# A change to a kernel

A Trainium2 kernel in Tile for eight cores. Each change is traced through the code before it is run; then its result is given, and at the end why.

## The inputs

From the reference program:

~~~python
kernel_name = 'mk_xattn_seq_d1_seqx_r2_543892'
~~~

The reference program's inputs, by name, type and shape, before any split over the cores:

~~~text
x: bfloat16 [2, 1024, 640]
ctx_768: bfloat16 [2, 2048, 384]
L0_xattn_Wq: bfloat16 [640, 640]
L0_xattn_Wk: bfloat16 [384, 640]
L0_xattn_Wv: bfloat16 [384, 640]
L0_xattn_Wq_ca: bfloat16 [4, 640]
L0_xattn_Wk_ca: bfloat16 [384, 640]
L0_xattn_Wv_ca: bfloat16 [384, 640]
L0_xattn_Wout: bfloat16 [640, 640]
L0_xattn_b_out: bfloat16 [640]
~~~

## The kernel

This version passes the check below.

~~~python
from contextlib import ExitStack
import ml_dtypes
import numpy as np
from concourse import bass, mybir
from concourse.libnrt import (
    PhysicalAddress,
    get_dma_mask_from_physical,
    logical_to_physical_core_id,
)
BF = mybir.dt.bfloat16
F32 = mybir.dt.float32
AF = mybir.ActivationFunctionType
ALU = mybir.AluOpType
AX = mybir.AxisListType
POOL = mybir.EngineType.Pool
SHIFT = 48.0
U = 99
NK = 2044
ISC = 80.0 ** -0.5
def input_shard_spec():
    return {
        "x": ("core_a", None, None),
        "ctx_768": ("core_a", None, None),
        "L0_xattn_Wk": (None, ("core_b", "hbm")),
        "L0_xattn_Wv": (None, ("core_b", "hbm")),
    }
def _consts():
    hd = np.arange(640)
    m = (hd[:, None] // 80 == np.arange(8)[None, :]).astype(np.float32)
    mask_hd = m.reshape(5, 128, 8).transpose(1, 0, 2).reshape(128, 40)
    p = np.arange(128)
    mask_g = ((p[:, None] % 32) // 4 == np.arange(8)[None, :]).astype(np.float32)
    rep = np.zeros((128, 128), np.float32)
    rep[:4] = p[None, :] % 4 == np.arange(4)[:, None]
    ident = np.eye(128, dtype=np.float32)
    cst = np.concatenate([ident, rep, mask_hd, mask_g], axis=1).astype(ml_dtypes.bfloat16)
    idx = np.linspace(0, 383, 1024).astype(np.int64)
    e = np.zeros((4, U, 256), np.float32)
    for j in range(4):
        for r in range(256):
            e[j, idx[256 * j + r] - 95 * j, r] = 1.0
    return cst, e.astype(ml_dtypes.bfloat16)
def _peer(arm, rank):
    chip = arm.logical - arm.logical % 8
    phys = logical_to_physical_core_id(chip + rank, arm.node_id_4)
    pa = PhysicalAddress.from_phys(phys, node_id=arm.node_id_4)
    mask = get_dma_mask_from_physical(int(arm) % 128, phys)
    return pa, mask
CH = ((0, 128), (128, 64), (192, 32), (224, 32))
OFF = (0, 0, 0, 32)
NC = len(CH)
def kernel(tc, ins, outs):
    nc = tc.nc
    out = outs[0]
    x = ins["x"][0]
    ctx = ins["ctx_768"][0]
    Wq, Wk, Wv = ins["L0_xattn_Wq"], ins["L0_xattn_Wk"], ins["L0_xattn_Wv"]
    Wqca, Wkca, Wvca = ins["L0_xattn_Wq_ca"], ins["L0_xattn_Wk_ca"], ins["L0_xattn_Wv_ca"]
    Wout, bout = ins["L0_xattn_Wout"], ins["L0_xattn_b_out"]
    cst_np, e_np = _consts()
    cst_d = nc.inline_tensor(cst_np, name="cst_tab")
    e_d = nc.inline_tensor(e_np, name="e_tab")
    groups = [list(range(8))]
    ENG = {
        mybir.EngineType.PE, mybir.EngineType.Activation, mybir.EngineType.DVE,
        mybir.EngineType.SP, mybir.EngineType.Pool,
    }
    with (
        tc.tile_pool(name="w", bufs=1) as wp,
        tc.tile_pool(name="pt", bufs=4) as ptp,
        tc.tile_pool(name="tmp", bufs=2) as tp,
        tc.tile_pool(name="ps", bufs=2, space=bass.MemoryType.PSUM) as ps,
        tc.tile_pool(name="po", bufs=2, space=bass.MemoryType.PSUM) as po,
        tc.tile_pool(name="pm", bufs=2, space=bass.MemoryType.PSUM) as pm,
        tc.manual_schedule(engines=ENG),
    ):
        def w(name, shape, dt=BF):
            return wp.tile(shape, dt, name=name)
        cst = w("cst", [128, 304])
        ident = cst[:, 0:128]
        rep = cst[0:4, 128:256]
        mhd = cst[:, 256:296].rearrange("p (k h) -> p k h", h=8)
        mg = cst[:, 296:304]
        wqca = w("wqca", [4, 640])
        wql = w("wql", [128, 5, 160])
        wkv = w("wkv", [128, 3, 2, 160])
        wqf = w("wqf", [128, 5, 640])
        wkca = w("wkca", [128, 3, 640])
        wvca = w("wvca", [128, 3, 640])
        wo = w("wo", [128, 5, 640])
        xT = w("xT", [128, 5, 1024])
        cT = w("cT", [128, 3, 2048])
        xa = w("xa", [128, 8, 8, 81])
        ca4 = w("ca4", [4, U])
        esel = w("esel", [U, 256])
        KVn = w("KVn", [128, 2, 16, 2, 128])
        QT = w("QT", [80, 2, 4, 256])
        KT = w("KT", [128, 16, 2, 128])
        P1 = w("P1", [128, 8, 800 + 32])
        warm = w("warm", [128, 512])
        def stile():
            return ps.tile([128, 2, 512], F32, name="s")
        def otile():
            return po.tile([128, 512], F32, name="o")
        def mtile():
            return pm.tile([128, 512], F32, name="m")
        flip = [0]
        def stt():
            flip[0] ^= 1
            return otile() if flip[0] else mtile()
        kq = lambda t: t.rearrange("(k p) n -> p k n", p=128)
        Vt = lambda kt, h, kk: KVn[:kk, 1, kt, h, 0:81]
        nc.vector.memset(warm[:], 0.0)
        jP = nc.gpsimd.partition_id() % 4
        nc.gpsimd.dma_start(out=ca4[:], in_=ctx[NK:NK + 4, bass.ds(jP * 95, U)])
        nc.gpsimd.dma_start(out=cst[:], in_=cst_d[:, :])
        nc.gpsimd.dma_start(out=wqca[:], in_=Wqca[:, :])
        jA = nc.scalar.partition_id() % 4
        nc.scalar.dma_start(out=wql[:], in_=kq(Wq[:, :])[:, :, bass.ds(jA * 160, 160)])
        for i in range(4):
            nc.sync.dma_start_transpose(out=xT[:, :, i * 256:(i + 1) * 256], in_=x[i * 256:(i + 1) * 256, :])
        def ld_ctx(eng, i):
            eng.dma_start_transpose(out=cT[:, :, i * 512:(i + 1) * 512], in_=ctx[i * 512:(i + 1) * 512, :])
        nc.scalar.dma_start(out=wkv[:, :, 0, :], in_=kq(Wk[:, :]))
        nc.scalar.dma_start(out=wkv[:, :, 1, :], in_=kq(Wv[:, :]))
        for i in range(4):
            ld_ctx(nc.sync, i)
        nc.vector.memset(KVn[:, 1, :, :, 80:81], 1.0)
        nc.gpsimd.memset(KVn[:, 0, 4:16, :, 80:128], 0.0)
        nc.gpsimd.memset(P1[:, :, 792:832], 0.0)
        nc.gpsimd.memset(xa[:, :, :, 80:81], 1.0)
        outr0 = w("outr0", [128, 8, 640])
        outrb = w("outrb", [128, 8, 640])
        outr = [outr0[:], outrb[0:64], outrb[64:96], outrb[96:128]]
        for q in (outr0, outrb):
            nc.gpsimd.memset(q[:].rearrange("p r n -> p (r n)").bitcast(F32), 0.0)
        mw = mtile()
        for i in range(9):
            nc.tensor.matmul(mw[:], lhsT=warm[:, 0:128], rhs=warm[:], start=True, stop=True)
        def q_piece(i):
            m = stt()
            for h in range(2):
                for k in range(5):
                    nc.tensor.matmul(
                        m[:80, h * 256:h * 256 + 256], lhsT=wql[:, k, h * 80:h * 80 + 80],
                        rhs=xT[:, k, i * 256:(i + 1) * 256], start=k == 0, stop=k == 4,
                    )
            nc.vector.tensor_copy(
                out=QT[:, :, i, :], in_=m[:80, :].rearrange("p (h q) -> p h q", h=2)
            )
        q_piece(0)
        q_piece(1)
        wbd = w("wbd", [128, 5, 8, 4])
        t0 = pm.tile([128, 5, 4], BF, name="m")
        for k in range(5):
            nc.tensor.transpose(t0[:, k, :], wqca[:, k * 128:(k + 1) * 128], ident[0:4, 0:4])
        nc.vector.tensor_tensor(
            wbd[:], t0[:].unsqueeze(2).broadcast_to([128, 5, 8, 4]),
            mhd.unsqueeze(3).broadcast_to([128, 5, 8, 4]), op=ALU.mult,
        )
        cab = w("cab", [128, 8, U])
        m = mtile()
        nc.tensor.matmul(m[:, 0:U], lhsT=rep, rhs=ca4[:], start=True, stop=True)
        nc.vector.tensor_tensor(
            cab[:], m[:, 0:U].unsqueeze(1).broadcast_to([128, 8, U]),
            mg.unsqueeze(2).broadcast_to([128, 8, U]), op=ALU.mult,
        )
        q_piece(2)
        q_piece(3)
        G = w("G", [128, 256])
        m = mtile()
        for k in range(5):
            for i in range(4):
                nc.tensor.matmul(
                    m[32 * i:32 * i + 32, 0:256], lhsT=wbd[:, k, :, :].rearrange("p h t -> p (h t)"),
                    rhs=xT[:, k, i * 256:(i + 1) * 256], start=k == 0, stop=k == 4,
                    tile_position=(0, 32 * i),
                )
        nc.vector.tensor_copy(out=G[:], in_=m[:, 0:256])
        def b_scores(sub, n):
            st = [stile() for _ in range(2)]
            for i in range(4):
                nc.tensor.matmul(
                    st[i // 2][:, i % 2, 0:4 * U], lhsT=G[32 * i:32 * i + 32, sub * 128:sub * 128 + 128],
                    rhs=cab[32 * i:32 * i + 32, 4 * n:4 * n + 4, :].rearrange("p h u -> p (h u)"),
                    start=True, stop=True, tile_position=(32 * i, 0),
                )
            for g in range(2):
                nc.scalar.activation(
                    out=P1[:, 4 * g:4 * g + 4, :].rearrange("p (i s) f -> p i s f", s=2)[
                        :, :, sub, 4 * n * U:4 * n * U + 4 * U],
                    in_=st[g][:, :, 0:4 * U], func=AF.Exp, scale=ISC,
                )
        def k_direct(h):
            m = stt()
            for k in range(3):
                nc.tensor.matmul(
                    m[:80, :], lhsT=wkv[:, k, 0, h * 80:h * 80 + 80], rhs=cT[:, k, 0:512],
                    start=k == 0, stop=k == 2,
                )
            nc.vector.tensor_copy(out=KT[:80, 0:4, h, :], in_=m[:80, :].rearrange("p (k q) -> p k q", k=4))
        def v_pair(kt):
            m = stt()
            for i in range(2):
                for k in range(3):
                    nc.tensor.matmul(
                        m[:, i * 160:i * 160 + 160], lhsT=cT[:, k, (kt + i) * 128:(kt + i + 1) * 128],
                        rhs=wkv[:, k, 1, :], start=k == 0, stop=k == 2,
                    )
            nc.vector.tensor_copy(
                out=KVn[:, 1, kt:kt + 2, :, 0:80], in_=m[:, 0:320].rearrange("p (k h d) -> p k h d", k=2, h=2)
            )
        def kv_tile(kt):
            m = stt() if kt < 12 else mtile()
            for k in range(3):
                nc.tensor.matmul(
                    m[:, 0:320], lhsT=cT[:, k, kt * 128:(kt + 1) * 128],
                    rhs=wkv[:, k, :, :].rearrange("p a n -> p (a n)"), start=k == 0, stop=k == 2,
                )
            nc.vector.tensor_copy(
                out=KVn[:, :, kt, :, 0:80], in_=m[:, 0:320].rearrange("p (a h d) -> p a h d", a=2, h=2)
            )
        def kt_tr(n):
            nc.sync.dma_start_transpose(
                out=KT[:, 4 * n:4 * n + 4, :, :].rearrange("p k h q -> p (k h) q"),
                in_=KVn[:, 0, 4 * n:4 * n + 4, :, :].rearrange("p k h d -> p (k h d)"),
            )
        b_scores(0, 0)
        k_direct(0)
        k_direct(1)
        b_scores(0, 1)
        v_pair(0)
        v_pair(2)
        b_scores(1, 0)
        for kt in range(4, 8):
            kv_tile(kt)
        kt_tr(1)
        b_scores(1, 1)
        for kt in range(8, 12):
            kv_tile(kt)
        kt_tr(2)
        car = w("car", [128, 3, 8, 4])
        nc.gpsimd.tensor_copy(out=car[:], in_=cT[:, :, NK:NK + 4].unsqueeze(2).broadcast_to([128, 3, 8, 4]))
        xn = w("xn", [128, 8, 640])
        for g in range(2):
            nc.gpsimd.dma_start(
                out=xn[:, 4 * g:4 * g + 4, :],
                in_=x[g * 512:(g + 1) * 512, :].rearrange("(k p) n -> p k n", p=128),
            )
        for g in range(8):
            nc.gpsimd.tensor_copy(out=xa[:, g, :, 0:80], in_=xn[:, g, :].rearrange("p (h d) -> p h d", d=80))
        nc.gpsimd.dma_start(out=esel[:], in_=e_d[bass.ds(jP, 1), :, :].rearrange("a u r -> (a u) r"))
        xb0 = w("xb0", [128, 640], F32)
        xb1 = w("xb1", [128, 2, 320], F32)
        xo0 = w("xo0", [128, 640])
        xo1 = w("xo1", [128, 2, 320])
        br0 = w("br0", [128, 640])
        br1 = w("br1", [128, 320])
        brow = bout[:].rearrange("(o n) -> o n", o=1)
        nc.gpsimd.dma_start(out=xo0[:], in_=x[bass.ds(jP * 256, 128), :])
        nc.gpsimd.dma_start(out=br0[:], in_=brow.broadcast_to([128, 640]))
        for n in range(2):
            nc.gpsimd.dma_start(
                out=xo1[64 * n:64 * n + 64, :, :],
                in_=x[bass.ds(jP * 256 + 128, 128), n * 320:n * 320 + 320].rearrange("(c p) n -> p c n", p=64),
            )
            nc.gpsimd.dma_start(
                out=br1[64 * n:64 * n + 64, :], in_=brow[:, n * 320:n * 320 + 320].broadcast_to([64, 320])
            )
        nc.gpsimd.tensor_tensor(xb0[:], xo0[:], br0[:], op=ALU.add)
        nc.gpsimd.tensor_tensor(xb1[:], xo1[:], br1[:].unsqueeze(1).broadcast_to([128, 2, 320]), op=ALU.add)
        v2bd = w("v2bd", [32, 8, 80])
        p2e = w("p2e", [32, 256])
        c1 = w("c1", [128, 8, 80])
        r1 = w("r1", [128, 8, 1], F32)
        c1T = w("c1T", [128, 5, U])
        q2T = w("q2T", [128, 5, U])
        k2bd = w("k2bd", [128, 5, 8, 4])
        fill = []
        def b_av(n):
            o = mtile()
            o4 = o[:, 0:324].rearrange("p (h d) -> p h d", d=81)
            for h in range(4):
                def one(h=h):
                    for kt in range(8):
                        hh = 4 * n + h
                        nc.tensor.matmul(
                            o4[:, h, :], lhsT=P1[:, kt, hh * U:hh * U + 128], rhs=xa[:, kt, hh, :],
                            start=kt == 0, stop=kt == 7,
                        )
                yield one
            def ev():
                nc.vector.reciprocal(r1[:U, 4 * n:4 * n + 4, :], o4[:U, :, 80:81])
                nc.vector.tensor_tensor(
                    c1[:U, 4 * n:4 * n + 4, :], o4[:U, :, 0:80],
                    r1[:U, 4 * n:4 * n + 4, :].broadcast_to([U, 4, 80]), op=ALU.mult,
                )
            ev()
        def b_late():
            yield from b_av(0)
            yield from b_av(1)
            def k2():
                o = mtile()
                o5 = o[:, 0:20].rearrange("p (m u) -> p m u", u=4)
                for m in range(5):
                    for k in range(3):
                        nc.tensor.matmul(
                            o5[:, m, :], lhsT=wkca[:, k, m * 128:(m + 1) * 128], rhs=cT[:, k, NK:NK + 4],
                            start=k == 0, stop=k == 2,
                        )
                nc.vector.tensor_tensor(
                    k2bd[:], o5.unsqueeze(2).broadcast_to([128, 5, 8, 4]),
                    mhd.unsqueeze(3).broadcast_to([128, 5, 8, 4]), op=ALU.mult,
                )
            yield k2
            def v2(n):
                o = mtile()
                for k in range(3):
                    nc.tensor.matmul(
                        o[:32, 0:320], lhsT=car[:, k, :, :].rearrange("p h t -> p (h t)"),
                        rhs=wvca[:, k, n * 320:(n + 1) * 320], start=k == 0, stop=k == 2,
                    )
                nc.vector.tensor_tensor(
                    v2bd[:, 4 * n:4 * n + 4, :], o[:32, 0:320].rearrange("p (h d) -> p h d", d=80),
                    mg[:32, 4 * n:4 * n + 4].unsqueeze(2).broadcast_to([32, 4, 80]), op=ALU.mult,
                )
            yield lambda: v2(0)
            yield lambda: v2(1)
            def tr():
                c1f = c1[:U].rearrange("p h d -> p (h d)")
                t1 = pm.tile([128, 5, 100], BF, name="m")
                for k in range(5):
                    nc.tensor.transpose(t1[:, k, 0:U], c1f[:, k * 128:(k + 1) * 128], ident[:U, :U])
                nc.vector.tensor_copy(out=c1T[:], in_=t1[:, :, 0:U])
            yield tr
            o = mtile()
            o5 = o[:, 0:5 * U].rearrange("p (m u) -> p m u", u=U)
            for m in range(5):
                def q2(m=m):
                    for k in range(5):
                        nc.tensor.matmul(
                            o5[:, m, :], lhsT=wqf[:, k, m * 128:(m + 1) * 128], rhs=c1T[:, k, :],
                            start=k == 0, stop=k == 4,
                        )
                yield q2
            nc.vector.tensor_copy(out=q2T[:], in_=o5)
            def sc2():
                o = mtile()
                for m in range(5):
                    nc.tensor.matmul(
                        o[:U, 0:32], lhsT=q2T[:, m, :], rhs=k2bd[:, m, :, :].rearrange("p h t -> p (h t)"),
                        start=m == 0, stop=m == 4,
                    )
                sc = o[:U, 0:32].rearrange("p (h t) -> p h t", t=4)
                mx = w("mx", [U, 8, 1], F32)
                nc.vector.reduce_max(mx[:], sc, axis=AX.X)
                d2 = w("d2", [U, 8, 4], F32)
                nc.vector.tensor_tensor(d2[:], sc, mx[:].broadcast_to([U, 8, 4]), op=ALU.subtract)
                nc.scalar.activation(out=d2[:], in_=d2[:], func=AF.Exp, scale=ISC)
                sm = w("sm", [U, 8, 1], F32)
                nc.vector.reduce_sum(sm[:], d2[:], axis=AX.X)
                nc.vector.reciprocal(sm[:], sm[:])
                p2 = w("p2", [U, 8, 4])
                nc.vector.tensor_tensor(p2[:], d2[:], sm[:].broadcast_to([U, 8, 4]), op=ALU.mult)
                return p2
            box = []
            yield lambda: box.append(sc2())
            def ex():
                o = mtile()
                nc.tensor.matmul(
                    o[:32, 0:256], lhsT=box[0][:].rearrange("p h t -> p (h t)"), rhs=esel[:], start=True, stop=True
                )
                nc.vector.tensor_copy(out=p2e[:], in_=o[:32, 0:256])
            yield ex
        ngrp = [nr * 4 // 128 for lo, nr in CH]
        hsn = [w(f"hsn{c}", [128, ngrp[c], 160]) for c in range(NC)]
        hsr = [w(f"hsr{c}", [CH[c][1], 4, 160]) for c in range(NC)]
        def send_hs(cc, c):
            nr = CH[c][1]
            g = 128 // nr
            for arm in tc.SwitchCoreId([POOL], n=256):
                r = arm.logical % 8
                b0, jj = r - r % 4, r % 4
                for d in range(4):
                    pa, mask = _peer(arm, b0 + d)
                    cc.remote_dma(
                        hsr[c][:, jj, :], hsn[c][nr * (d % g):nr * (d % g) + nr, d // g, :], remote_sem=cc.sems[c],
                        pid=pa.pnc, routing_id=pa.rid, dma_engine_mask=mask,
                    )
        def wait_hs(cc, c):
            for arm in tc.SwitchCoreId([POOL], n=256):
                r = arm.logical % 8
                tot = sum(bin(_peer(arm, r - r % 4 + q)[1]).count("1") for q in range(4))
                cc.wait_inc(cc.sems[c], tot, acquire=[hsr[c][:]])
        def send_res(cc, c, res):
            nr = CH[c][1]
            for arm in tc.SwitchCoreId([POOL], n=256):
                r = arm.logical % 8
                pa, mask = _peer(arm, 0)
                if c == 0:
                    parts = [(outr[c][:, r, :], res[:])]
                else:
                    parts = [
                        (outr[c][:, r, n * 320:n * 320 + 320], res[64 * n + OFF[c]:64 * n + OFF[c] + nr, :])
                        for n in range(2)
                    ]
                for dst, src in parts:
                    cc.remote_dma(
                        dst, src, remote_sem=cc.sems[NC + c],
                        pid=pa.pnc, routing_id=pa.rid, dma_engine_mask=mask,
                    )
        def store(cc, c):
            for arm in tc.SwitchCoreId([POOL], n=256):
                if arm.logical % 8 == 0:
                    tot = sum(bin(_peer(arm, q)[1]).count("1") for q in range(8)) * (1 if c == 0 else 2)
                    cc.wait_inc(cc.sems[NC + c], tot, acquire=[outr[c]])
            lo, nr = CH[c]
            ov = out[:, :, :].rearrange("b (d q) n -> q (b d) n", d=4)[lo:lo + nr]
            nst = 4 if c == 0 else 1
            for q in range(nst):
                k = 8 // nst
                nc.sync.dma_start(out=ov[:, q * k:q * k + k, :], in_=outr[c][:, q * k:q * k + k, :])
        def out_proj(cc, c):
            lo, nr = CH[c]
            hr = hsr[c][:].rearrange("p j n -> p (j n)")
            v2f = v2bd[:].rearrange("p h d -> p (h d)")
            hT = w(f"hT{c}", [128, 5, nr])
            res = w(f"res{c}", [128, 640 if c == 0 else 320])
            def trs(a, b):
                mt = mtile()
                for m in range(a, b):
                    oo = mt[:, (m - a) * nr:(m - a) * nr + nr]
                    nc.tensor.matmul(oo, lhsT=hr[:, m * 128:(m + 1) * 128], rhs=ident[:nr, :nr], start=True, stop=False)
                    nc.tensor.matmul(
                        oo, lhsT=v2f[:, m * 128:(m + 1) * 128], rhs=p2e[:, lo:lo + nr], start=False, stop=True,
                    )
                nc.vector.tensor_copy(
                    out=hT[:, a:b, :].rearrange("p m q -> p (m q)"), in_=mt[:, 0:(b - a) * nr]
                )
            if c == 0:
                yield lambda: trs(0, 4)
                yield lambda: trs(4, 5)
                for n in range(2):
                    def mm(n=n):
                        mt = mtile()
                        for k in range(5):
                            nc.tensor.matmul(
                                mt[:, 0:320], lhsT=hT[:, k, :], rhs=wo[:, k, n * 320:(n + 1) * 320],
                                start=k == 0, stop=k == 4,
                            )
                        nc.vector.tensor_tensor(
                            res[:, n * 320:(n + 1) * 320], mt[:, 0:320], xb0[:, n * 320:(n + 1) * 320], op=ALU.add
                        )
                    yield mm
            else:
                yield lambda: trs(0, 5)
                def mm():
                    mt = mtile()
                    for k in range(5):
                        for n in range(2):
                            nc.tensor.matmul(
                                mt[64 * n + OFF[c]:64 * n + OFF[c] + nr, 0:320], lhsT=hT[:, k, :],
                                rhs=wo[:, k, n * 320:(n + 1) * 320], start=k == 0, stop=k == 4,
                                tile_position=(0, 64 * n + OFF[c]),
                            )
                    for n in range(1 if nr == 64 else 2):
                        sl = slice(0, 128) if nr == 64 else slice(64 * n + OFF[c], 64 * n + OFF[c] + nr)
                        nc.vector.tensor_tensor(
                            res[sl, :], mt[sl, 0:320], xb1[sl, min(c - 1, 1), :], op=ALU.add
                        )
                yield mm
            yield lambda: send_res(cc, c, res)
        steps = [(c, i) for c, (lo, nr) in enumerate(CH) for i in range(16 * nr // 128)]
        NS = len(steps)
        acc = {}
        def scores(i):
            c, t = steps[i]
            lo, nr = CH[c]
            kp = 128 // nr
            s = stile()
            sf = s[:].rearrange("p a n -> p (a n)")
            for a in range(kp):
                for h in range(2):
                    o0 = (a * 2 + h) * 4 * nr
                    nc.tensor.matmul(
                        sf[:, o0:o0 + 4 * nr], lhsT=KT[0:80, kp * t + a, h, :], rhs=QT[:, h, :, lo:lo + nr],
                        start=True, stop=True,
                    )
            P = ptp.tile([128, 1024], BF, name="P")
            nc.scalar.activation(out=P[:], in_=sf, func=AF.Exp, scale=ISC, bias=-SHIFT)
            return P
        def av(i, P):
            c, t = steps[i]
            nr = CH[c][1]
            kp = 128 // nr
            ng = ngrp[c]
            if t == 0:
                if c == 0:
                    acc[c] = [otile()[:, 0:324].rearrange("p (g e) -> p g e", e=81) for h in range(2)]
                else:
                    o = otile()[:, 0:2 * ng * 81].rearrange("p (h g e) -> p h g e", h=2, e=81)
                    acc[c] = o
            for a in range(kp):
                kt = kp * t + a
                kk = 128 if kt < 15 else 124
                for h in range(2):
                    for g in range(ng):
                        o0 = (a * 2 + h) * 4 * nr + g * 128
                        o = acc[c][h][:, g, :] if c == 0 else acc[c][:, h, g, :]
                        nc.tensor.matmul(
                            o, lhsT=P[:kk, o0:o0 + 128], rhs=Vt(kt, h, kk),
                            start=kt == 0 and g == 0 and (h == 0 or c == 0), stop=kt == 15, skip_group_check=True,
                        )
        def evac(c):
            ng = ngrp[c]
            hv = hsn[c][:].rearrange("p g (h d) -> p h g d", h=2)
            rc = w(f"rc{c}", [128, 2, ng, 1], F32)
            for h in range(2 if c == 0 else 1):
                sl = slice(h, h + 1) if c == 0 else slice(0, 2)
                o = acc[c][h].unsqueeze(1) if c == 0 else acc[c]
                nc.vector.reciprocal(rc[:, sl], o[:, :, :, 80:81])
                nc.vector.tensor_tensor(
                    hv[:, sl], o[:, :, :, 0:80], rc[:, sl].broadcast_to([128, 1 if c == 0 else 2, ng, 80]),
                    op=ALU.mult,
                )
        def kv3():
            for kt in range(12, 16):
                yield lambda kt=kt: kv_tile(kt)
            kt_tr(3)
            nc.sync.dma_start(out=wkca[:], in_=kq(Wkca[:, :]))
            nc.sync.dma_start(out=wvca[:], in_=kq(Wvca[:, :]))
            nc.sync.dma_start(out=wqf[:], in_=kq(Wq[:, :]))
            nc.sync.dma_start(out=wo[:], in_=kq(Wout[:, :]))
        def pull(g):
            for f in g:
                f()
                return True
            return False
        def drain(g):
            while pull(g):
                pass
        gb = b_late()
        kg = kv3()
        fillers = [(0, 960, kg)] * 4 + [(4, 0, kg)]
        fillers += [(5, 648, gb)] * 8 + [(11, 200, gb)] + [(11, 960, gb)] * 2 + [(13, 495, gb)]
        fillers += [(14, 495, gb)] * 5 + [(16, 200, gb), (18, 256, gb)]
        with ExitStack() as es:
            cc = None
            og = {}
            Ps = {0: scores(0), 1: scores(1)}
            for i in range(NS):
                c, t = steps[i]
                if i == 5:
                    cc = es.enter_context(tc.collective(
                        replica_groups=groups, shared_outs=[*[q[:] for q in hsr], *outr], sems=2 * NC
                    ))
                    og = {q: out_proj(cc, q) for q in range(NC)}
                if i + 2 < NS:
                    Ps[i + 2] = scores(i + 2)
                av(i, Ps.pop(i))
                if t == 16 * CH[c][1] // 128 - 1:
                    evac(c)
                    send_hs(cc, c)
                used = 0
                while fillers and used < 900 and fillers[0][0] <= i:
                    e, k, g = fillers.pop(0)
                    pull(g)
                    used += k
                if i == 18:
                    drain(gb)
                    wait_hs(cc, 0)
                if 19 <= i <= 22:
                    pull(og[0])
                    if i == 22:
                        drain(og[0])
                if i == 25:
                    store(cc, 0)
                if i == 26:
                    wait_hs(cc, 1)
                if 27 <= i <= 28:
                    pull(og[1])
                    if i == 28:
                        drain(og[1])
                if i == 30:
                    wait_hs(cc, 2)
                    pull(og[2])
                if i == 31:
                    store(cc, 1)
            drain(og[2])
            wait_hs(cc, 3)
            drain(og[3])
            store(cc, 2)
            store(cc, 3)
~~~

## The check

Each version is built for the chip and then run in the instruction-level simulator with its race detector on. The run must end, and the outputs must be finite and agree with the reference within bounds. A version can fail by a data race, a semaphore race, a deadlock, NaN or inf, wrong values, a read of memory that it has not written, or a refusal by the build. The simulator fills memory that was never written with NaN and refuses most reads of bytes that still belong to an earlier tile. Tile gives a tile its slot at its first write; tiles of one tag take their slots in the order in which the code first writes them, while other ready work may be reordered; a deadlock over slots is found when the kernel is built.

## Change 1, to the kernel above

~~~diff
--- before.py
+++ after.py
@@ -94,7 +94,7 @@
         ca4 = w("ca4", [4, U])
         esel = w("esel", [U, 256])
         KVn = w("KVn", [128, 2, 16, 2, 128])
-        QT = w("QT", [80, 2, 4, 256])
+        QT = w("QT", [128, 2, 4, 256])
         KT = w("KT", [128, 16, 2, 128])
         P1 = w("P1", [128, 8, 800 + 32])
         warm = w("warm", [128, 512])
@@ -111,6 +111,8 @@
         kq = lambda t: t.rearrange("(k p) n -> p k n", p=128)
         Vt = lambda kt, h, kk: KVn[:kk, 1, kt, h, 0:81]
         nc.vector.memset(warm[:], 0.0)
+        nc.vector.memset(QT[64:128].rearrange("p h d q -> p (h d q)").bitcast(F32), 0.0)
+        nc.vector.memset(KT[64:128, 0:4].rearrange("p k h q -> p (k h q)").bitcast(F32), 0.0)
         jP = nc.gpsimd.partition_id() % 4
         nc.gpsimd.dma_start(out=ca4[:], in_=ctx[NK:NK + 4, bass.ds(jP * 95, U)])
         nc.gpsimd.dma_start(out=cst[:], in_=cst_d[:, :])
@@ -132,6 +134,9 @@
         outr0 = w("outr0", [128, 8, 640])
         outrb = w("outrb", [128, 8, 640])
         outr = [outr0[:], outrb[0:64], outrb[64:96], outrb[96:128]]
+        hTs = [w(f"hT{c}", [128, 5, max(nr, 64)]) for c, (lo, nr) in enumerate(CH)]
+        for c in (2, 3):
+            nc.gpsimd.memset(hTs[c][:].rearrange("p k q -> p (k q)").bitcast(F32), 0.0)
         for q in (outr0, outrb):
             nc.gpsimd.memset(q[:].rearrange("p r n -> p (r n)").bitcast(F32), 0.0)
         mw = mtile()
@@ -146,7 +151,7 @@
                         rhs=xT[:, k, i * 256:(i + 1) * 256], start=k == 0, stop=k == 4,
                     )
             nc.vector.tensor_copy(
-                out=QT[:, :, i, :], in_=m[:80, :].rearrange("p (h q) -> p h q", h=2)
+                out=QT[:80, :, i, :], in_=m[:80, :].rearrange("p (h q) -> p h q", h=2)
             )
         q_piece(0)
         q_piece(1)
@@ -211,7 +216,7 @@
                 out=KVn[:, 1, kt:kt + 2, :, 0:80], in_=m[:, 0:320].rearrange("p (k h d) -> p k h d", k=2, h=2)
             )
         def kv_tile(kt):
-            m = stt() if kt < 12 else mtile()
+            m = stt() if kt < 8 else mtile()
             for k in range(3):
                 nc.tensor.matmul(
                     m[:, 0:320], lhsT=cT[:, k, kt * 128:(kt + 1) * 128],
@@ -232,13 +237,11 @@
         v_pair(0)
         v_pair(2)
         b_scores(1, 0)
-        for kt in range(4, 8):
+        for kt in range(4, 7):
             kv_tile(kt)
+        b_scores(1, 1)
+        kv_tile(7)
         kt_tr(1)
-        b_scores(1, 1)
-        for kt in range(8, 12):
-            kv_tile(kt)
-        kt_tr(2)
         car = w("car", [128, 3, 8, 4])
         nc.gpsimd.tensor_copy(out=car[:], in_=cT[:, :, NK:NK + 4].unsqueeze(2).broadcast_to([128, 3, 8, 4]))
         xn = w("xn", [128, 8, 640])
@@ -424,7 +427,8 @@
             lo, nr = CH[c]
             hr = hsr[c][:].rearrange("p j n -> p (j n)")
             v2f = v2bd[:].rearrange("p h d -> p (h d)")
-            hT = w(f"hT{c}", [128, 5, nr])
+            hT = hTs[c]
+            of = OFF[c]
             res = w(f"res{c}", [128, 640 if c == 0 else 320])
             def trs(a, b):
                 mt = mtile()
@@ -435,7 +439,7 @@
                         oo, lhsT=v2f[:, m * 128:(m + 1) * 128], rhs=p2e[:, lo:lo + nr], start=False, stop=True,
                     )
                 nc.vector.tensor_copy(
-                    out=hT[:, a:b, :].rearrange("p m q -> p (m q)"), in_=mt[:, 0:(b - a) * nr]
+                    out=hT[:, a:b, of:of + nr], in_=mt[:, 0:(b - a) * nr].rearrange("p (m q) -> p m q", q=nr)
                 )
             if c == 0:
                 yield lambda: trs(0, 4)
@@ -459,15 +463,11 @@
                     for k in range(5):
                         for n in range(2):
                             nc.tensor.matmul(
-                                mt[64 * n + OFF[c]:64 * n + OFF[c] + nr, 0:320], lhsT=hT[:, k, :],
+                                mt[64 * n:64 * n + 64, 0:320], lhsT=hT[:, k, :],
                                 rhs=wo[:, k, n * 320:(n + 1) * 320], start=k == 0, stop=k == 4,
-                                tile_position=(0, 64 * n + OFF[c]),
+                                tile_position=(0, 64 * n),
                             )
-                    for n in range(1 if nr == 64 else 2):
-                        sl = slice(0, 128) if nr == 64 else slice(64 * n + OFF[c], 64 * n + OFF[c] + nr)
-                        nc.vector.tensor_tensor(
-                            res[sl, :], mt[sl, 0:320], xb1[sl, min(c - 1, 1), :], op=ALU.add
-                        )
+                    nc.vector.tensor_tensor(res[:], mt[:, 0:320], xb1[:, min(c - 1, 1), :], op=ALU.add)
                 yield mm
             yield lambda: send_res(cc, c, res)
         steps = [(c, i) for c, (lo, nr) in enumerate(CH) for i in range(16 * nr // 128)]
@@ -483,7 +483,7 @@
                 for h in range(2):
                     o0 = (a * 2 + h) * 4 * nr
                     nc.tensor.matmul(
-                        sf[:, o0:o0 + 4 * nr], lhsT=KT[0:80, kp * t + a, h, :], rhs=QT[:, h, :, lo:lo + nr],
+                        sf[:, o0:o0 + 4 * nr], lhsT=KT[:, kp * t + a, h, :], rhs=QT[:, h, :, lo:lo + nr],
                         start=True, stop=True,
                     )
             P = ptp.tile([128, 1024], BF, name="P")
@@ -523,9 +523,11 @@
                     hv[:, sl], o[:, :, :, 0:80], rc[:, sl].broadcast_to([128, 1 if c == 0 else 2, ng, 80]),
                     op=ALU.mult,
                 )
-        def kv3():
-            for kt in range(12, 16):
+        def kv23():
+            for kt in range(8, 16):
                 yield lambda kt=kt: kv_tile(kt)
+                if kt == 11:
+                    kt_tr(2)
             kt_tr(3)
             nc.sync.dma_start(out=wkca[:], in_=kq(Wkca[:, :]))
             nc.sync.dma_start(out=wvca[:], in_=kq(Wvca[:, :]))
@@ -540,8 +542,8 @@
             while pull(g):
                 pass
         gb = b_late()
-        kg = kv3()
-        fillers = [(0, 960, kg)] * 4 + [(4, 0, kg)]
+        kg = kv23()
+        fillers = [(0, 960, kg)] * 8 + [(4, 0, kg)]
         fillers += [(5, 648, gb)] * 8 + [(11, 200, gb)] + [(11, 960, gb)] * 2 + [(13, 495, gb)]
         fillers += [(14, 495, gb)] * 5 + [(16, 200, gb), (18, 256, gb)]
         with ExitStack() as es:
@@ -562,7 +564,7 @@
                     evac(c)
                     send_hs(cc, c)
                 used = 0
-                while fillers and used < 900 and fillers[0][0] <= i:
+                while fillers and used < 1200 and fillers[0][0] <= i:
                     e, k, g = fillers.pop(0)
                     pull(g)
                     used += k
@@ -575,11 +577,11 @@
                         drain(og[0])
                 if i == 25:
                     store(cc, 0)
-                if i == 26:
+                if i == 25:
                     wait_hs(cc, 1)
-                if 27 <= i <= 28:
+                if 26 <= i <= 27:
                     pull(og[1])
-                    if i == 28:
+                    if i == 27:
                         drain(og[1])
                 if i == 30:
                     wait_hs(cc, 2)
~~~

### Trace

1. The hunks, in order.
 - `QT` grows from 80 to 128 partitions.
 - Two VectorE memsets: `QT[64:128]`, and `KT[64:128, 0:4]`.
 - `hTs` is built early with widths `max(nr, 64)`; GpSimd zeroes `hTs[2]` and `hTs[3]`.
 - `q_piece` writes `QT[:80]`.
 - `kv_tile` uses `stt()` below kt 8, else `mtile()`.
 - kv tiles 8 to 11 and `kt_tr(2)` leave the prologue; `b_scores(1, 1)` precedes `kv_tile(7)`.
 - `out_proj` takes `hTs[c]` and copies into columns `of:of + nr`.
 - The last projection writes 64 rows per half, with one full-height add.
 - `scores` contracts over 128 rows.
 - `kv3` becomes `kv23`, eight fillers, budget 900 to 1200.
 - `wait_hs(cc, 1)` moves from 26 to 25, `og[1]` from 27–28 to 26–27.

2. QT rows. Does the 128-row read meet unwritten bytes? The memset covers rows 64 to 127, 2*4*256 = 2048 bf16, an even count, so 1024 fp32 words. `q_piece(i)` then writes rows 0 to 79 of column block i, for i = 0 to 3. Rows 64 to 79 are written twice, both times by VectorE on one tile, memset first in program order, and Tile tracks the overlap. Rows 80 to 127 stay zero, so every row has a writer.

3. KT rows. For tiles 0 to 3 the memset covers 4*2*128 = 1024 contiguous bf16 on rows 64 to 127, and `k_direct(0)` and `k_direct(1)` overwrite rows 0 to 79 for both h. For tiles 4 to 15, `kt_tr(n)` transposes `KVn[:, 0, 4n:4n+4, :, :]`, whose innermost length is 128, so all 128 KT rows are written. Columns 80 to 127 of that source come from `nc.gpsimd.memset(KVn[:, 0, 4:16, :, 80:128], 0.0)`, which stays. Extra rows contribute 0*0 in every tile; no NaN and no changed score.

4. Is `kt_tr(2)` issued before its readers and after its sources? `fillers = [(0, 960, kg)] * 8` with budget 1200: the first pull gives 960, the second 1920, so two per trip. i = 0 runs kt 8, 9; i = 1 runs 10, 11. At i = 2 the next pull resumes after the yield for 11, calls `kt_tr(2)`, then yields 12; 13 follows. i = 3 runs 14, 15. At i = 4 the (4, 0) entry resumes, issues `kt_tr(3)` and the four weight loads, and ends. `scores(8)` is traced in trip 6 and `scores(12)` in trip 10; `av(8)` reads V in trip 8. Both transposes are traced earlier than their readers, so the dependencies exist. All transposes remain on the sync queue, and all are traced before the collective opens at i = 5, where kt_tr(3) already stood.

5. Slots of tag "o". From i = 0 `acc[0]` holds both `otile` slots until `evac(0)` at i = 15. A kv filler using `stt()` would ask for a third. kt 8 to 15 now all take `mtile()`, and kt 4 to 7 run wholly in the prologue and are evacuated by their own copies. Thus no "o" request lies between `av(0)` and `evac(0)`. That question closes on `m = stt() if kt < 8 else mtile()`.

6. Does the new budget shift `b_late` wrongly? i = 5 to 8 take two 648 entries each (1296 ends it): eight `one` pulls. i = 11: 200, then 1160, still below 1200, then 2120, so `k2`, `v2(0)`, `v2(1)` all run there; formerly the third waited a trip. `wkca` and `wvca` were loaded in trip 4. i = 13 runs `tr`; i = 14 three `q2`, i = 15 two; i = 16 `sc2`; i = 18 `ex`. That is 19 pulls for 19 yields. Tag "m" holds one long tile through four `one` pulls, and one through the `q2` pulls, with only gb working between, so two slots suffice.

7. hT layout. Widths are 128, 64, 64, 64. For c = 2, `of` = 0, columns 0 to 31 hold data and 32 to 63 the memset zeros; for c = 3, `of` = 32 and the halves swap. The memset spans 5*64 = 320 bf16, 160 fp32 words. The copy's shapes agree: `[128, b-a, nr]` on both sides; for c = 0 that is [128, 4, 128] from 512 columns, then [128, 1, 128]. For c = 1 the tile is filled completely by `trs(0, 5)`. The loop variable `c` set to 3 in the kernel scope is rebound by `c, t = steps[i]`; the functions using `c` have their own.

8. The projection matmul. `lhsT=hT[:, k, :]` has 64 columns and output `mt[64n:64n+64]`, tile column 64n: 0 or 64. The Trainium skill, PSUM page, says the zero region of a first matmul is its bank on the quadrants it writes. For n = 0 that is quadrants 0 and 1, for n = 1 quadrants 2 and 3, so the interleaved start flags do not clear each other. All 128 rows are written; unused rows get zero sums. The add reads `xb1[:, min(c-1,1), :]`, written whole. For c = 3, row 64n+32+p needs x row 128+64+32+p = 224+p, which matches lo = 224. `send_res` still sends rows 64n+OFF to +nr. Values hold.

9. Pool order around the moved wait. Chunk 1 ends at i = 23, where `send_hs(cc, 1)` runs. At i = 25 each core runs `store(cc, 0)`, then `wait_hs(cc, 1)`. Rank 0's store wait needs `send_res(0)` from all ranks, issued at i = 22, whose own wait at i = 18 needs only `send_hs(0)` of i = 15. No earlier wait depends on something later. At i = 26 `trs` reads `hsr[1]` after the wait; at i = 27 `evac(2)` and `send_hs(2)` come first, then `mm` and `send_res(1)`. `store(cc, 1)` stays at 31. Semaphore indices 0 to 7 and totals are untouched; no cycle, no shared count.

10. Space and legality. Growth is 2*5*32*2 = 640 bytes per partition from the wider hT; QT's per-partition size is unchanged. The new memsets target SBUF with fp32 views starting at partitions 64 or 0. `res[:]` adds from one PSUM input and one SBUF input, legal for VectorE.

11. Weighing. The riskiest new access is the 128-row read of KT and QT in `scores`; it closes on the two VectorE memsets together with the retained `KVn` zero fill at 80:128. Next comes the wider hT, closed by the GpSimd memset of `hTs[2]` and `hTs[3]`. No fault was met; the forecast is that the version passes.

Verdict before the run: it passes the check (chance of passing: 88 in 100).

### Result

The version passed the check.

## Why change 1 passed

A near version read memory that it had not written, or went out of bounds:

~~~text
concourse.bass_interp.WorkerFailure: Worker process crashed during simulation: 3 (exit code 1)
Worker 3 raised RuntimeError: Attempt to read data for psum tensor m_6856 (id: 86) accessed memory that's potentially conflicting with
- m_4943 (line 106, id: 81)
~~~

From that version to this one:

~~~diff
--- before.py
+++ after.py
@@ -135,4 +135,7 @@
         outrb = w("outrb", [128, 8, 640])
         outr = [outr0[:], outrb[0:64], outrb[64:96], outrb[96:128]]
+        hTs = [w(f"hT{c}", [128, 5, max(nr, 64)]) for c, (lo, nr) in enumerate(CH)]
+        for c in (2, 3):
+            nc.gpsimd.memset(hTs[c][:].rearrange("p k q -> p (k q)").bitcast(F32), 0.0)
         for q in (outr0, outrb):
             nc.gpsimd.memset(q[:].rearrange("p r n -> p (r n)").bitcast(F32), 0.0)
@@ -425,5 +428,6 @@
             hr = hsr[c][:].rearrange("p j n -> p (j n)")
             v2f = v2bd[:].rearrange("p h d -> p (h d)")
-            hT = w(f"hT{c}", [128, 5, nr])
+            hT = hTs[c]
+            of = OFF[c]
             res = w(f"res{c}", [128, 640 if c == 0 else 320])
             def trs(a, b):
@@ -436,5 +440,5 @@
                     )
                 nc.vector.tensor_copy(
-                    out=hT[:, a:b, :].rearrange("p m q -> p (m q)"), in_=mt[:, 0:(b - a) * nr]
+                    out=hT[:, a:b, of:of + nr], in_=mt[:, 0:(b - a) * nr].rearrange("p (m q) -> p m q", q=nr)
                 )
             if c == 0:
@@ -460,7 +464,7 @@
                         for n in range(2):
                             nc.tensor.matmul(
-                                mt[64 * n + OFF[c]:64 * n + OFF[c] + nr, 0:320], lhsT=hT[:, k, :],
+                                mt[64 * n:64 * n + 64, 0:320], lhsT=hT[:, k, :],
                                 rhs=wo[:, k, n * 320:(n + 1) * 320], start=k == 0, stop=k == 4,
-                                tile_position=(0, 64 * n + OFF[c]),
+                                tile_position=(0, 64 * n),
                             )
                     nc.vector.tensor_tensor(res[:], mt[:, 0:320], xb1[:, min(c - 1, 1), :], op=ALU.add)
~~~

The whole-height add `nc.vector.tensor_tensor(res[:], mt[:, 0:320], xb1[:, min(c - 1, 1), :], op=ALU.add)` reads 128 rows of `mt`, so all of them must have been written under that tile. In the near version the add is already whole-height, but the matmul writes `mt[64 * n + OFF[c]:64 * n + OFF[c] + nr, 0:320]`. For chunk 2 (`nr` 32, offset 0) that is rows 0–31 and 64–95; rows 32–63 and 96–127 still hold an earlier tile of tag "m". The simulator refuses that read, and the message names `m_6856` against `m_4943`. It does not name the chunk; chunk 2 is likely, being the first with `nr` 32.

This version writes `mt[64 * n:64 * n + 64, 0:320]`, 64 rows per half. That needs a 64-column `lhsT`, hence `max(nr, 64)`, the `of:of + nr` copy and the GpSimd memset; unused rows become zero sums.

The original kernel was protected by its sliced add, `slice(64 * n + OFF[c], 64 * n + OFF[c] + nr)`, which read only written rows. The rule, that most reads of bytes that still belong to an earlier tile are refused, comes from the message and the stated check.

The trace in hindsight. Step 8 decided the case: "All 128 rows are written; unused rows get zero sums", which is exactly the condition the near version breaks, and step 7 closes its operand side, 5*64 = 320 bf16 zeroed for `hTs[2]` and `hTs[3]`. Recounted and right: 2048 elements in the `QT` memset, two kv pulls per trip, 19 pulls for 19 yields, 640 bytes of growth, x row 224 + p for chunk 3. Step 9 reaches its order soundly, although `wait_inc` by default holds no engine. The pass settles, in the simulator, the 128-row contraction and the earlier chunk 1 wait; a chip run is not run.

To carry over. When per-slice reads of a PSUM tile are merged into one whole-height read, count the rows that the matmuls write in that same tile for the narrowest chunk, and check that a widened `lhsT` is initialised in its padding columns.
